# A change to a kernel

A Trainium2 kernel in raw Bass. Each change is traced through the code before it is run; then its result is given, and at the end why.

## The inputs

From the reference program:

~~~python
kernel_name = 'mk_seq_preln_d1_jaxref_r2_f092b4'
_drawn_inputs = setup_inputs
def setup_inputs(seed: int=0):
    np.random.seed(seed)
    _w = jnp.asarray
    def _L0_attn_setup():
        import jax, jax.numpy as jnp
        import numpy as np
        import math
        B, L, D, N = (8, 2048, 512, 16)
        key = jax.random.key(seed)
        k1, k2, k3, k4, k5, k6 = jax.random.split(key, 6)
        return {'x': jax.random.normal(k1, (B, L, D), dtype=jnp.float32), 'delta': jax.random.normal(k2, (D, N, 1), dtype=jnp.float32), 'alpha': jax.random.normal(k3, (D, N, 1), dtype=jnp.float32), 'beta': jax.random.normal(k4, (D, N, 1), dtype=jnp.float32), 'gamma': jax.random.normal(k5, (D, N), dtype=jnp.float32), 'omega': jax.random.normal(k6, (D,), dtype=jnp.float32)}
    _L0_attn_in = _L0_attn_setup()
    def _L0_ffn_setup():
        import jax, jax.numpy as jnp
        import numpy as np
        SL, BS, HS = (1024, 4, 512)
        FF = 2048
        E, RANK, TOPK = (8, 64, 2)
        key = jax.random.key(seed)
        ks = jax.random.split(key, 7)
        s = 0.02
        return {'x': jax.random.normal(ks[0], (SL, BS, HS), jnp.float32), 'expert_weights': jax.random.uniform(ks[1], (SL * BS, TOPK), jnp.float32), 'expert_indices': jax.random.randint(ks[2], (SL * BS, TOPK), 0, E).astype(jnp.int32), 'w1_A': jax.random.normal(ks[3], (E * RANK, HS), jnp.float32) * s, 'w1_B': jax.random.normal(ks[4], (E * RANK, FF), jnp.float32) * s, 'w2_A': jax.random.normal(ks[5], (E * RANK, FF), jnp.float32) * s, 'w2_B': jax.random.normal(ks[6], (E * RANK, HS), jnp.float32) * s}
    _L0_ffn_in = _L0_ffn_setup()
    _d = {'L0_attn_x': _L0_attn_in['x'], 'L0_attn_delta': _L0_attn_in['delta'], 'L0_attn_alpha': _L0_attn_in['alpha'], 'L0_attn_beta': _L0_attn_in['beta'], 'L0_attn_gamma': _L0_attn_in['gamma'], 'L0_attn_omega': _L0_attn_in['omega'], 'L0_ffn_expert_weights': _L0_ffn_in['expert_weights'], 'L0_ffn_expert_indices': _L0_ffn_in['expert_indices'], 'L0_ffn_w1_A': _L0_ffn_in['w1_A'], 'L0_ffn_w1_B': _L0_ffn_in['w1_B'], 'L0_ffn_w2_A': _L0_ffn_in['w2_A'], 'L0_ffn_w2_B': _L0_ffn_in['w2_B']}
    _x0 = _d['L0_attn_x']
    _d['L0_attn_x'] = jax.random.normal(jax.random.fold_in(jax.random.key(seed), 1), (8, 4096, 512), dtype=_x0.dtype)
    del _x0
    return _d
def setup_inputs(seed=0):
    import zlib
    import numpy as np
    out = dict(_drawn_inputs(seed))
    spreads = {}
    factors = {'L0_ffn_expert_weights': 8.0,
     'L0_ffn_w1_A': 8.0,
     'L0_ffn_w1_B': 8.0,
     'L0_ffn_w2_A': 8.0,
     'L0_ffn_w2_B': 8.0}
    for name, (base, spread) in spreads.items():
        noise = np.random.default_rng([zlib.crc32(name.encode()), seed]).standard_normal(out[name].shape)
        drawn = base * np.exp(spread * noise) if base else spread * noise
        out[name] = jnp.asarray(drawn.astype(out[name].dtype))
    for name, factor in factors.items():
        out[name] = (out[name] * factor).astype(out[name].dtype)
    return out
~~~

## The kernel

This version passes the check below. Parts that the changes do not touch are left out, as marked.

~~~python
from contextlib import ExitStack
import concourse.bass as bass
from concourse import mybir
F32 = mybir.dt.float32
I32 = mybir.dt.int32
ALU = mybir.AluOpType
ACT = mybir.ActivationFunctionType
AX_X = mybir.AxisListType.X
P = 128
FAR = 1e36
TINY = 1e-30
EPS = 1e-5
def wait(eng, sem, value):
    if isinstance(value, int) and value <= 0:
        return
    eng.wait_ge(sem, value)
def now(eng, *values):
    for v in values:
        if not isinstance(v, int):
            eng.compute_val(v)
def hold(eng, sem, value, met):
    now(eng, value)
    eng.wait_ge(met, 1)
    wait(eng, sem, value)
def build(nc, x, delta, alpha, beta, gamma, omega, ew, ei, w1a, w1b, w2a, w2b, out, ei_experts=8):
    B, L, D = x.shape
    N = gamma.shape[1]
    CH = L // P
    HB = P // CH
    NH = B // HB
    DG = D // P
    R = B * CH
    UC = P // N
    NU = D // UC
    UT = P // UC
    KD = 2 * UC
    NK = D // KD
    SB = KD // 2
    BT = UT // 2
    NT = NH * DG
    NB = NT * BT
    QB = UC // 2
    CR = 2 * P
    LR = 4
    LBUF = 4
    NL = P // LR
    LR2 = 4
    PIECES = 16
    PR = P // PIECES
    YP = CH // PR
    WL = 4
    ZR = P // 4
    assert UC == 8 and NH == 2 and HB * NH == B and NL % LBUF == 0
    E = ei_experts
    RANK = w1a.shape[0] // E
    T = ei.shape[0]
    TK = ei.shape[1]
    FF = w1b.shape[1]
    ER = E * RANK
    KC = D // P
    FC = FF // P
    TT = T // P
    QT = 2 * P
    NQ = (T * TK + E * (QT - 1)) // QT
    NSC = NQ * QT // P
    SL = NQ * QT
    QR = FC // 4
    NOWHERE = 1 << 20
    assert T == L and PIECES % 4 == 0
    assert TK * TT == 2 * NK and TT * 4 == P
    assert NQ % 2 == 1 and NQ >= TT + 3 and T + SL <= HB * L and LR2 * TT == P and NSC <= P
    assert T <= L and ER == D and RANK == 64 and TK == 2 and TT % 2 == 0 and FC % 4 == 0
    x_rows = x.rearrange("b (c s) d -> s (b c) d", s=P)
    o_rows = out.rearrange("b (c s) d -> s (b c) d", s=P)
    o_tok = out.rearrange("b l d -> (b l) d")
    ctx = ExitStack()
    with ctx:
        def sb(name, shape, dt=F32):
            return ctx.enter_context(nc.sbuf_tensor(name, shape, dt))
        def sem(name):
            return ctx.enter_context(nc.semaphore(name))
        taps_d = nc.dram_tensor("taps_d", [NK, SB, P + ZR, 2], F32).ap()
        decay_d = nc.dram_tensor("decay_d", [NK, P, N, KD], F32).ap()
        y_d = nc.dram_tensor("y_d", [T + 1, D], F32).ap()
        slot_d = nc.dram_tensor("slot_d", [SL, 2], F32).ap()
        xb = sb("xb", [P, 2, P, P])
        wb = sb("wb", [P, 2, SB, 2, P])
        near = sb("near", [P, 2, SB, 3, N])
        dk = sb("dk", [P, 2, N * KD])
        wide = sb("wide", [P, 2 * UC * P])
# ... lines 91 to 143 left out
        taps_in = wide[:].rearrange("p (s m) -> p s m", s=SB)
# ... lines 145 to 192 left out
        ps = ctx.enter_context(nc.psum_tensor("ps", [P, 8, 512], F32))
# ... lines 194 to 201 left out
        s_dec = sem("s_dec")
        s_tapd = [sem(f"s_tapd{k}") for k in range(2)]
        s_dk = sem("s_dk")
        s_wd = sem("s_wd")
        s_keep = sem("s_keep")
        s_load = [sem(f"s_load{k}") for k in range(LBUF)]
        s_free = sem("s_free")
        s_load2 = [sem(f"s_load2{k}") for k in range(LR2)]
        s_free2 = sem("s_free2")
        s_dv = sem("s_dv")
        s_std = sem("s_std")
        s_x = sem("s_x")
        s_w = sem("s_w")
        s_cen = sem("s_cen")
        s_rev = sem("s_rev")
        s_xn = sem("s_xn")
        s_loc = sem("s_loc")
        s_cs = sem("s_cs")
        s_tr = sem("s_tr")
        s_sh = sem("s_sh")
        s_ca = sem("s_ca")
        s_st = sem("s_st")
        s_pe = sem("s_pe")
        s_ev = sem("s_ev")
        s_out = sem("s_out")
        s_first = sem("s_first")
        s_outa = sem("s_outa")
        s_outb = sem("s_outb")
        s_copy = sem("s_copy")
        s_idx = sem("s_idx")
        s_rt = sem("s_rt")
# ... lines 233 to 242 left out
        s_w2b = sem("s_w2b")
        s_wz = sem("s_wz")
        s_pg = sem("s_pg")
        s_g = [sem(f"s_g{k}") for k in range(4)]
# ... lines 247 to 250 left out
        s_tt = sem("s_tt")
        s_xt = sem("s_xt")
        s_w1 = sem("s_w1")
        s_a = sem("s_a")
        s_at = sem("s_at")
        s_wu = [sem(f"s_wu{k}") for k in range(2)]
        s_up = sem("s_up")
# ... lines 258 to 266 left out
        NCONST = 30
        NROUTE = 47
        DV_STATS = 9
        block = ctx.enter_context(nc.Block())
        def tile_half(i):
            return (i // BT) % 2
        xb_row = xb[:].rearrange("p h a b -> p (h a) b")
        def unit_view(eng, i, k):
            row = tile_half(i) * P
            col = (i % BT) * KD + k * UC
            if not isinstance(i, int):
                row, col = eng.snap(row), eng.snap(col)
            return xb_row[:, bass.ds(row, P), bass.ds(col, UC)]
        def in_pairs(eng, n, step, later=None, lag=2):
            def pair(q):
                for k in range(2):
                    j = q * 2 + k
                    step(j, k)
                    if later is not None and not (isinstance(j, int) and j < lag):
                        later(j - lag, (k - lag) % 2)
# ... lines 287 to 293 left out
        def over_tiles(eng, tile, after_rows=None):
            tile(0, 0, True, False)
            tile(1, 1, False, True)
            tile(2, 0, False, True)
            with eng.Fori(2, TT // 2 + 1) as p:
                tile(p * 2 - 1, 1, False, True)
                tile(p * 2, 0, False, True)
            if after_rows is not None:
                after_rows()
            with eng.Fori(TT // 2 + 1, (NQ - 1) // 2) as p:
                tile(p * 2 - 1, 1, False, False)
                tile(p * 2, 0, False, False)
            tile(NQ - 2, 1, False, False)
            tile(NQ - 1, 0, False, False)
        def turn_bank(c):
            return c % 4
        def is_in(q, n):
            return not isinstance(q, int) or q < n
        def expert(eng, q):
            at = q if isinstance(q, int) else eng.snap(q)
            return eng.value_load(t_e[0:1, bass.ds(at, 1)], min_val=0, max_val=E - 1)
        def over_blocks(eng, g, step):
            step(g * NK, True, False)
            with eng.Fori(g * NK + 1, (g + 1) * NK - 1) as i:
                step(i, False, False)
            step((g + 1) * NK - 1, False, True)
        def tiles_in(i, g):
            return (i // BT) * 16 * PIECES + g * 16 * (TT - PIECES)
        @block.gpsimd
        def _(pool):
            n = 0
            def const(ins):
                nonlocal n
                n += 1
                ins.then_inc(s_const, 1)
                pool.wait_ge(s_const, n)
            const(pool.memset(om[:], 0.0))
            const(pool.memset(ident[:], 1.0))
            const(pool.affine_select(out=ident[:], in_=ident[:], compare_op=ALU.is_equal, fill=0.0,
                                     base=0, pattern=[[-1, P]], channel_multiplier=1))
            const(pool.memset(own[:], 1.0))
            const(pool.affine_select(out=own[:], in_=own[:], compare_op=ALU.is_ge, fill=0.0,
                                     base=0, pattern=[[-N, UC]], channel_multiplier=1))
            const(pool.affine_select(out=own[:], in_=own[:], compare_op=ALU.is_ge, fill=0.0,
                                     base=N - 1, pattern=[[N, UC]], channel_multiplier=-1))
            const(pool.iota(back[:], pattern=[[-1, P]], base=P - 1, channel_multiplier=0,
                            allow_small_or_imprecise_dtypes=True))
            const(pool.memset(zero, 0.0))
            const(pool.memset(eps[:], EPS))
            const(pool.memset(wide[:], 0.0))
            const(pool.memset(near[:], 0.0))
            const(pool.tensor_tensor(half[:], own[:, 0:2], own[:, 2:4], ALU.add))
            const(pool.tensor_tensor(half[:], half[:], own[:, 4:6], ALU.add))
            const(pool.tensor_tensor(half[:], half[:], own[:, 6:8], ALU.add))
            const(pool.tensor_scalar(half[:], half[:], -FAR, FAR, ALU.mult, ALU.add))
            cv = far[:, 0:CR].rearrange("p (j t) -> p j t", j=2)
            const(pool.iota(cv, pattern=[[0, 2], [1, P]], base=1, channel_multiplier=0,
                            allow_small_or_imprecise_dtypes=True))
            for j in range(2):
                const(pool.tensor_scalar(cv[:, j, :], cv[:, j, :], half[:, j:j + 1], None, ALU.max))
            const(pool.memset(far[:, CR:], float(P)))
            const(pool.memset(far[:, CR:].rearrange("p (b c) -> p b c", b=HB)[:, :, 0:1], FAR))
            const(pool.memset(shift_s[:], 0.0))
            const(pool.iota(e_of, pattern=[[1, E], [0, TT]], base=0, channel_multiplier=0,
                            allow_small_or_imprecise_dtypes=True))
            const(pool.iota(tok_of[:], pattern=[[1, TT]], base=0, channel_multiplier=TT,
                            allow_small_or_imprecise_dtypes=True))
            const(pool.memset(ones, 1.0))
            const(pool.memset(tri, 1.0))
            const(pool.affine_select(out=tri, in_=tri, compare_op=ALU.is_gt, fill=0.0,
                                     base=0, pattern=[[1, P]], channel_multiplier=-1))
            const(pool.iota(t_of, pattern=[[1, NQ], [0, E]], base=0, channel_multiplier=0,
                            allow_small_or_imprecise_dtypes=True))
            const(pool.memset(slot_init, 0.0))
            const(pool.iota(slot_init[:, :, 0], pattern=[[1, P]], base=T, channel_multiplier=P,
                            allow_small_or_imprecise_dtypes=True))
            const(pool.memset(t_e[:], 0))
            assert n == NCONST, n
            def keep(q):
                for k in range(LBUF):
                    at = q * (LBUF * LR) + k * LR
                    if not isinstance(at, int):
                        at = pool.snap(at)
                    if isinstance(q, int):
                        pool.wait_ge(s_load[k], 16 * (q + 1))
                    else:
                        hold(pool, s_load[k], 16 * (q + 1), s_const)
                    pool.tensor_copy(xb_row[:, bass.ds(at, LR), :], loadbuf[:, k, :, 0:P]).then_inc(s_keep, 1)
            keep(0)
            with pool.Fori(1, NL // LBUF) as q:
                keep(q)
            pool.wait_ge(s_rt, NROUTE)
            pool.wait_ge(s_slot0, 16)
            pool.wait_ge(s_dv, DV_STATS)
            pos_col = posi[:].rearrange("p k j -> p (k j)")
            row_col = rowf[:].rearrange("p k j w -> p (k j w)")
            def stage(i, k):
                col = 2 * i + k
                at = 2 * col
                if not isinstance(i, int):
                    col, at = pool.snap(col), pool.snap(at)
                wait(pool, s_scat[k], 16 * i)
                pool.tensor_copy(stage_p[:, k:k + 1], pos_col[:, bass.ds(col, 1)]).then_inc(s_stg, 1)
                pool.tensor_copy(stage_r[:, k, :], row_col[:, bass.ds(at, 2)]).then_inc(s_stg, 1)
            def send(i, k, final):
                hold(pool, s_stg, 2 * (2 * i + k + 1), s_const)
                pool.indirect_dma_start(
                    out=slot_d, out_offset=bass.IndirectOffsetOnAxis(ap=stage_p[:, k:k + 1], axis=0),
                    in_=stage_r[:, k, :], in_offset=None,
                    bounds_check=SL - 1, oob_is_err=False).then_inc(s_scat[k], 16)
                if not (final and k == 1):
                    stage(i if k == 0 else i + 1, 1 - k)
            def place_decays(i):
                h = i % 2
                if not isinstance(i, int):
                    h = pool.snap(h)
                dst = near[:, bass.ds(h, 1)].rearrange("p h s z n -> p (h s) z n")[:, :, 0:3:2, :]
                src = dk[:, bass.ds(h, 1)].rearrange("p h (n s d) -> p (h s) d n", s=SB, d=2)
                wait(pool, s_loc, 2 * (i - 1))
                wait(pool, s_dk, 16 * (i + 1))
                pool.tensor_copy(dst, src).then_inc(s_wd, 1)
            def scatter(q, k):
                at = q * 2 if isinstance(q, int) else pool.snap(q * 2)
                for h in range(2):
                    wait(pool, s_s[2 * (1 - k) + h], 16 * ((q + 1) // 2))
                pool.tensor_copy(pick_s[:, 2 * k:2 * k + 2], slot_s[:, bass.ds(at, 2)]).then_inc(s_pk, 1)
                hold(pool, s_pk, q + 1, s_const)
                for h in range(2):
                    hold(pool, s_ys, 2 * q + h + 1, s_const)
                    pool.indirect_dma_start(
                        out=o_tok, out_offset=bass.IndirectOffsetOnAxis(ap=pick_s[:, 2 * k + h:2 * k + h + 1], axis=0),
                        in_=route_o[:, k, h, :], in_offset=None,
                        bounds_check=B * L - 1, oob_is_err=True, compute_op=ALU.add).then_inc(s_s[2 * k + h], 16)
            def centres(g):
                def centre(i, first, final):
                    for k in range(2):
                        u = 2 * i + k
                        wait(pool, s_x, tiles_in(i, g))
                        wait(pool, s_xn, u - 1)
                        pool.tensor_tensor(cen[:, k].rearrange("p d r -> p r d"), unit_view(pool, i, k),
                                           mean[:, g * P:(g + 1) * P][:, :, None].to_broadcast([P, P, UC]),
                                           ALU.subtract).then_inc(s_cen, 1)
                        if g == 1 and first and k == 0:
                            scatter(NQ - 1, 0)
                        if k == 0:
                            place_decays(i)
                        if g == 0:
                            send(i, k, final)
                over_blocks(pool, g, centre)
# ... lines 443 to 445 left out
            def gather(q, k):
                at = q * 2 if isinstance(q, int) else pool.snap(q * 2)
                wait(pool, s_tt, 2 * (q - 1))
                for h in range(2):
                    wait(pool, s_g[2 * k + h], 16 * (q // 2))
                pool.tensor_copy(pick_g[:, 2 * k:2 * k + 2], slot_g[:, bass.ds(at, 2)]).then_inc(s_pg, 1)
                hold(pool, s_pg, q + 1, s_const)
                for h in range(2):
                    pool.indirect_dma_start(
                        out=tok_x[:, k, h, :], out_offset=None, in_=y_d,
                        in_offset=bass.IndirectOffsetOnAxis(ap=pick_g[:, 2 * k + h:2 * k + h + 1], axis=0),
                        bounds_check=T, oob_is_err=False).then_inc(s_g[2 * k + h], 16)
            def stage_up(q, e):
                col = pool.snap(e * RANK)
                wait(pool, s_a, q)
                pool.tensor_copy(w1as, w1at[:, :, bass.ds(col, RANK)]).then_inc(s_w1, 1)
            def stage_down(q, e, b):
                col = pool.snap(e * RANK)
                wait(pool, s_dn, 4 * (q - 1) + b + 1)
                dst = w2as.rearrange("p (h f) r -> p h f r", h=2)[:, :, 2 * b:2 * b + 2, :]
                src = w2at[:, :, bass.ds(col, RANK)].rearrange("p (h f) r -> p h f r", h=2)[:, :, 2 * b:2 * b + 2, :]
                pool.tensor_copy(dst, src).then_inc(s_w2, 1)
            def tile(q, k, first, rows):
                if is_in(q, NQ - 2):
                    gather(q + 2, k)
                if is_in(q, NQ - 1):
                    e = expert(pool, q + 1)
                    stage_up(q + 1, e)
                    stage_down(q + 1, e, 0)
                else:
                    pool.wait_ge(s_a, NQ)
                    pool.memset(wide[:], 0.0).then_inc(s_wz, 1)
                if not first:
                    if isinstance(q, int) and q == 1:
                        pool.wait_ge(s_copy, 64)
                        pool.wait_ge(s_outa, 16 * (PIECES // 2 - YP))
                        pool.wait_ge(s_outb, 16 * (PIECES // 2))
                    scatter(q - 1, 1 - k)
                if is_in(q, NQ - 1):
                    for b in range(1, 4):
                        stage_down(q + 1, e, b)
            pool.wait_ge(s_sf, 4)
            pool.wait_ge(s_first, 16 * YP * DG)
            pool.wait_ge(s_yz, 16)
            gather(0, 0)
            gather(1, 1)
            e = expert(pool, 0)
            pool.wait_ge(s_wc, KC)
            stage_up(0, e)
            pool.wait_ge(s_wc, KC + FC)
            for b in range(4):
                stage_down(0, e, b)
            over_tiles(pool, tile)
            pool.wait_ge(s_wz, 1)
            pool.wait_ge(s_dn, 4 * NQ)
            pool.wait_ge(s_dv, 2 * DV_STATS)
            centres(1)
        @block.sync
        def _(sp):
            def piece(g, t, j, per=PR):
                v = (t % 2) * P + j * per, g * P + j * per, (t % DG) * P
                return [a if isinstance(a, int) else sp.snap(a) for a in v]
            def load_tile(g, t, pieces, stored=None, per=PR):
                for j in pieces:
                    r0, row, d0 = piece(g, t, j, per)
                    if stored is not None:
                        y_done, o_done = stored(j)
                        wait(sp, s_first, y_done)
                        wait(sp, s_out, o_done)
                    sp.dma_start(xb_row[:, bass.ds(r0, per), :], x_rows[:, bass.ds(row, per), bass.ds(d0, P)])\
                      .then_inc(s_x, 16)
            y_rows = y_d[0:T].rearrange("(c s) d -> s c d", s=P)
            def stored(g, t):
                def until(j):
                    if g == 1:
                        return 0, 16 * (PIECES - YP) * (DG - 1) + 16 * PIECES * (t - DG) + 16 * (j + 1)
                    if j < YP:
                        return 16 * YP * t + 16 * (j + 1), 0
                    return 0, 16 * (PIECES - YP) * t + 16 * (j + 1 - YP)
                return until
            def store_tile(g, t, pieces):
                for j in pieces:
                    r0, row, d0 = piece(g, t, j)
                    if g == 0 and j < YP:
                        sp.dma_start(y_rows[:, j * PR:(j + 1) * PR, bass.ds(d0, P)],
                                     xb_row[:, bass.ds(r0, PR), :]).then_inc(s_first, 16)
                    else:
                        sp.dma_start(o_rows[:, bass.ds(row, PR), bass.ds(d0, P)],
                                     xb_row[:, bass.ds(r0, PR), :]).then_inc(s_out, 16)
# ... lines 535 to 541 left out
            sp.wait_ge(s_const, 1)
            sp.dma_start(om[0:SB // 2], omega.rearrange("(u s d) -> s u d", d=2, s=SB // 2)).then_inc(s_om, 16)
            with sp.Fori(1, NL // LBUF) as q:
                for k in range(LBUF):
# ... lines 546 to 553 left out
            sp.dma_start(slot_d.rearrange("(c p) w -> c p w", p=P), slot_init).then_inc(s_slot0, 16)
            sp.dma_start(y_d[T:T + 1].rearrange("a (p z) -> (a p) z", z=4 * ZR),
                         zero[0:D // (4 * ZR)].rearrange("p a z -> p (a z)")).then_inc(s_yz, 16)
            sp.dma_start(taps_d.rearrange("k s i d -> (k s) i d")[:, P:P + ZR, :]
                         .rearrange("(a p) i d -> p a (i d)", p=P), zero).then_inc(s_tab, 16)
            sp.wait_ge(s_tab, 16)
            sp.wait_ge(s_keep, NL)
            for k in range(2):
                sp.wait_ge(s_tapd[k], 16 * (NK // 2))
            sp.wait_ge(s_dec, 16 * NK)
            def load_weights(i):
                kb, h = i % NK, i % 2
                if not isinstance(i, int):
                    kb, h = sp.snap(kb), sp.snap(h)
                row = taps_d[bass.ds(kb, 1)].rearrange("k s i d -> k (s i d)")
                dec = decay_d[bass.ds(kb, 1)].rearrange("k s n d -> (k s) (n d)")
                loads, turned, placed = 16 * WL * i, 2 * i, i - 1
                kept = 16 * i
                now(sp, loads, turned, placed, kept)
                wait(sp, s_w, loads)
                wait(sp, s_rev, turned)
                for s0 in range(0, P, P // 4):
                    reach = P - s0
                    src = bass.AP(row.tensor, row.offset + s0 * 2,
                                  [[2, P // 4], [2 * (P + ZR), SB], [1, 2 * reach]])
                    sp.dma_start(taps_in[s0:s0 + P // 4, :, 0:2 * reach], src).then_inc(s_w, 16)
                wait(sp, s_wd, placed)
                wait(sp, s_dk, kept)
                sp.dma_start(dk[:, bass.ds(h, 1)].rearrange("p h m -> p (h m)"), dec).then_inc(s_dk, 16)
            weights = [(load1a, w1a.rearrange("(m p) d -> p m d", p=P))]
            weights += [(load2a[:, m, :], w2a[m * P:(m + 1) * P, :]) for m in range(KC)]
            def tile(g, t, first, final):
                for b in range(BT):
                    if not (first and g == 1 and b < 1):
                        load_weights(t * BT + b)
                    if b == 1 and not first:
                        wait(sp, s_ev, UT * t)
                    for j in range(2 * PIECES * (b - 1) // (BT - 1), 2 * PIECES * b // (BT - 1)):
                        if first and 0 <= j < PIECES:
                            load_tile(g, t + 1, [j])
                        elif not first and 0 <= j < PIECES:
                            store_tile(g, t - 1, [j])
                        elif PIECES <= j < 2 * PIECES and not first and not final:
                            load_tile(g, t + 1, [j - PIECES], stored(g, t - 1))
                    if final and g == 0 and 4 <= b < 4 + len(weights):
                        if b == 4:
                            sp.wait_ge(s_out, 16 * (PIECES - YP) * t)
                            sp.wait_ge(s_first, 16 * YP * t)
                        for dst, src in weights[2 * (b - 4):2 * (b - 3)]:
                            sp.dma_start(dst, src).then_inc(s_wl, 16)
            def tiles(g):
                t0 = g * DG
                tile(g, t0, True, False)
                with sp.Fori(t0 + 1, t0 + DG - 1) as t:
                    tile(g, t, False, False)
                tile(g, t0 + DG - 1, False, True)
            tiles(0)
            for k in range(2):
                sp.wait_ge(s_scat[k], 16 * NK)
            sp.dma_start(slots_l[:], slot_d.rearrange("(c p) w -> c p w", p=P)).then_inc(s_slots, 16)
            sp.wait_ge(s_ev, UT * DG)
            store_tile(0, DG - 1, range(YP))
            def up_load(q, k):
                row = sp.snap(expert(sp, q) * RANK)
                wait(sp, s_up, 4 * (q - 1))
                for h in range(2):
                    sp.dma_start(w1bs[h * RANK:(h + 1) * RANK, k, :],
                                 w1b[bass.ds(row, RANK), h * (FF // 2):(h + 1) * (FF // 2)]).then_inc(s_wu[k], 16)
            r0, d0 = ((DG - 1) % 2) * P, (DG - 1) * P
            for j in range(YP, PIECES):
                sp.dma_start(o_rows[:, j * PR:(j + 1) * PR, d0:d0 + P], xb_row[:, r0 + j * PR:r0 + (j + 1) * PR, :])\
                  .then_inc(s_outa if j < PIECES // 2 else s_outb, 16)
                if j == PIECES // 2 - 1:
                    up_load(0, 0)
# ... lines 628 to 633 left out
                  .then_inc(s_w2b, 16)
            sp.wait_ge(s_first, 16 * YP * DG)
            for j in range(4):
                rows = slice(j * (T // 4), (j + 1) * (T // 4))
                sp.dma_start(o_tok[rows, :], y_d[rows, :]).then_inc(s_copy, 16)
            sp.wait_ge(s_wt, KC + FC)
            load_tile(1, DG, [0, 1], per=P // TT)
            with sp.Fori(1, TT // 2) as p:
                for k in range(2):
                    up_load(p * 2 + k, k)
                    load_tile(1, DG, [p * 2 + k], per=P // TT)
            with sp.Fori(TT // 2, (NQ - 1) // 2) as p:
                for k in range(2):
                    up_load(p * 2 + k, k)
            up_load(NQ - 1, 0)
            sp.wait_ge(s_wz, 1)
            load_weights(NK)
            sp.wait_ge(s_dv, 2 * DV_STATS)
            sp.wait_ge(s_wo, 2 * NQ)
            tiles(1)
            sp.wait_ge(s_ev, UT * NT)
            store_tile(1, NT - 1, range(PIECES))
            for k in range(2):
                for h in range(2):
                    sp.wait_ge(s_s[2 * k + h], 16 * ((NQ + 1 - k) // 2))
            sp.wait_ge(s_copy, 64)
            sp.wait_ge(s_outa, 16 * (PIECES // 2 - YP))
            sp.wait_ge(s_out, 16 * (PIECES - YP) * (DG - 1) + 16 * PIECES * DG)
        @block.scalar
        def _(act):
            act.wait_ge(s_par, 64)
# ... lines 665 to 669 left out
            def table(i, h):
                ii = i if isinstance(i, int) else act.snap(i)
                wait(act, s_tap, i - 1)
                for k in range(2):
                    col = 2 * i + k
                    col = col if isinstance(col, int) else act.snap(col)
                    act.activation(own_coef[:, 2 * h + k, :], own[:], ACT.Copy, scale=coef[:, bass.ds(col, 1)])
                    act.activation(decay[:, 2 * h + k, :], back[:], ACT.Exp, scale=rate[:, bass.ds(col, 1)])\
                       .then_inc(s_exp, 1)
            def decays_out(i, h):
                ii = i if isinstance(i, int) else act.snap(i)
                dst = decay_d[bass.ds(ii, 1)].rearrange("k s n d -> s k (n d)")
                src = decays[:, bass.ds(ii, 1)].rearrange("p k n d -> p k (n d)")
                wait(act, s_cp, i + 1)
                act.dma_start(dst, src).then_inc(s_dec, 16)
                act.dma_start(taps_d[bass.ds(ii, 1), :, 0:P, :].rearrange("z (k s) i d -> s (z k) (i d)", k=2),
                              turned_taps[:, h].rearrange("p k i d -> p k (i d)")).then_inc(s_tapd[h], 16)
            def table_out(i, h):
# ... lines 688 to 692 left out
                for k in range(2):
                    act.activation(turned_taps[:, h, k].rearrange("p i d -> p d i"),
                                   ps[0:SB // 2, 4 * h, 2 * k * P:2 * (k + 1) * P].rearrange("p (d i) -> p d i", d=2),
                                   ACT.Copy)
                    dst = decays[:, bass.ds(ii, 1), :, k * UC:(k + 1) * UC].rearrange("p k n d -> p (k n) d")
                    ins = act.activation(dst.rearrange("p n d -> p d n"),
                                         ps[:, 4 * h + 1, k * P:(k + 1) * P]
                                         .rearrange("p (d n) -> p d n", d=UC), ACT.Copy)
                ins.then_inc(s_cp, 1)
            act.wait_ge(s_const, NCONST)
            in_pairs(act, NK, table, table_out, lag=1)
            def deviations(g):
                act.wait_ge(s_dv, (g + 1) * DV_STATS - 1)
                act.activation(rstd[:, g * P:(g + 1) * P], var[:, g * P:(g + 1) * P], ACT.Sqrt,
                               bias=eps[:, 0:1]).then_inc(s_std, 1)
            decays_out(NK - 1, 1)
            deviations(0)
            def steps(i, first, final):
                for k in range(2):
                    u = 2 * i + k
                    col = 2 * (i % NK) + k
                    if not isinstance(i, int):
                        col = act.snap(col)
                    wait(act, s_pe, QB * (u - 1))
                    act.activation(carry[:, k, 0:CR + P], far[:], ACT.Exp, scale=rate[:, bass.ds(col, 1)])\
                       .then_inc(s_ca, 1)
                    wait(act, s_cs, u + 1)
                    wait(act, s_st, u - 1)
                    act.activation(shift_s[:, k, :, 1:CH],
                                   ps[:, QB * k, 2 * P:3 * P]
                                   .rearrange("p (b c) -> p b c", b=HB)[:, :, 0:CH - 1],
                                   ACT.Copy, scale=coef[:, bass.ds(col, 1)]).then_inc(s_sh, 1)
                    if not final:
                        reverse(i + 1, k)
            def reverse(i, k):
                h = i % 2
                if not isinstance(i, int):
                    h = act.snap(h)
                pairs = slice(k * QB, (k + 1) * QB)
                dst = wb[:, bass.ds(h, 1)].rearrange("p h s d m -> p (h s) d m")[:, pairs]
                src = taps_in[:, pairs].rearrange("p s (m d) -> p s d m", d=2)[:, :, :, ::-1]
                wait(act, s_w, 16 * WL * (i + 1))
                wait(act, s_loc, 2 * (i - 1))
                act.activation(dst, src, ACT.Copy).then_inc(s_rev, 1)
            def reversed_first(g):
                for k in range(2):
                    reverse(g * NK, k)
            act.wait_ge(s_rt, NROUTE)
            reversed_first(0)
            over_blocks(act, 0, steps)
            def weights_out(c0, c1):
                for c in range(c0, c1):
                    dst = w1at[:, c, :] if c < KC else w2at[:, c - KC, :]
                    act.wait_ge(s_wt, c + 1)
                    act.activation(dst, ps[:, turn_bank(c), :], ACT.Copy).then_inc(s_wc, 1)
            weights_out(0, KC)
            def turned(q):
                for h in range(2):
                    wait(act, s_tt, 2 * q + h + 1)
                    act.activation(tok_t[:, 2 * h:2 * h + 2, :].rearrange("p c t -> p (c t)"), ps[:, 6 + h, :],
                                   ACT.Copy)\
                       .then_inc(s_xt, 1)
            def deviation(q, k):
                wait(act, s_tv, 2 * q + 2)
                act.activation(tstd[:, k, :], tmean[:, k, :, 1], ACT.Sqrt, bias=eps[:, 0:1]).then_inc(s_ts, 1)
            def gelu_table():
                act.activation(spare[:], eps[:], ACT.Gelu)
            def load2(n, i):
                at = P + n
                if not isinstance(n, int):
                    at = act.snap(at)
                wait(act, s_free2, n - LR2 + 1)
                act.dma_start(ring2[:, i], x_rows[:, bass.ds(at, 1), :].rearrange("s r d -> s (r d)"))\
                   .then_inc(s_load2[i], 16)
            def tile(q, k, first, rows):
                for b in range(4):
                    wait(act, s_up, 4 * q + b + 1)
                    wait(act, s_dn, 4 * q + b - 1)
                    act.activation(act_h[:, b % 2].rearrange("p f t -> p (f t)"),
# ... lines 772 to 797 left out
        def _(dve):
            stats1 = wb_row[:, KC * ER:KC * ER + 6 * P].rearrange("p (r f) -> p r f", f=6)
            def row_stats(q):
                for k in range(LBUF):
                    wait(dve, s_load[k], 16 * (q + 1))
                    for r in range(LR):
                        at = q * (LBUF * LR) + k * LR + r
                        if not isinstance(q, int):
                            at = dve.snap(at)
                        ins = dve.bn_stats(stats1[:, bass.ds(at, 1), :].rearrange("p a b -> p (a b)"),
                                           loadbuf[:, k, r, :])
                    ins.then_inc(s_free, 1)
            def row_stats_rest():
                with dve.Fori(3, NL // LBUF) as q:
                    row_stats(q)
                dve.wait_ge(s_free, NL)
            def row_stats2(n, i):
                at = n if isinstance(n, int) else dve.snap(n)
                wait(dve, s_load2[i], 16 * (n // LR2 + 1))
                dve.bn_stats(stats2[:, bass.ds(at, 1), :].rearrange("p a b -> p (a b)"),
                             ring2[:, i, :]).then_inc(s_free2, 1)
            def statistics(g, st_of):
                n = g * DV_STATS
                def chain(ins):
                    nonlocal n
                    n += 1
                    ins.then_inc(s_dv, 1)
                    dve.wait_ge(s_dv, n)
# ... lines 826 to 856 left out
                def rt(ins):
                    nonlocal n
                    n += 1
                    ins.then_inc(s_rt, 1)
                    dve.wait_ge(s_rt, n)
                def over_e(ap):
                    return ap[:, :, None].to_broadcast([P, E, TT])
                def over_t(ap):
                    return ap[:, None, :].to_broadcast([P, E, TT])
# ... lines 866 to 916 left out
            def stage(g, i, k):
                u = 2 * i + k
                wait(dve, s_loc, u - 1)
                wait(dve, s_cen, u + 1)
                dve.tensor_tensor(xn[:, k], cen[:, k],
                                  rstd[:, g * P:(g + 1) * P][:, None, :].to_broadcast([P, UC, P]),
                                  ALU.mult).then_inc(s_xn, 1)
            def add(i, k):
                u = 2 * i + k
                view = unit_view(dve, i, k)
                wait(dve, s_pe, QB * (u + 1))
                view = view.rearrange("p r (b d) -> p r b d", d=2)
                dve.tensor_tensor(view, view, ps[:, QB * k:QB * k + QB, 0:2 * P]
                                  .rearrange("p b (d r) -> p r b d", d=2), ALU.add).then_inc(s_ev, 1)
            def steps(g, i, first, final):
                for k in range(2):
                    u = 2 * i + k
# ... lines 934 to 936 left out
                    wait(dve, s_ca, u + 1)
                    wait(dve, s_pe, QB * (u - 1))
                    dve.tensor_tensor_scan(state[:, k, :], carry[:, k, CR:CR + P],
                                           shift_s[:, k].rearrange("p b c -> p (b c)"), 0.0,
# ... lines 941 to 953 left out
            def token_stats(q, k):
                for h in range(2):
                    wait(dve, s_g[2 * k + h], 16 * (q // 2 + 1))
                    dve.bn_stats(tstat[:, k, h, :], tok_x[:, k, h, :]).then_inc(s_ch, 1)
                for h in range(2):
                    hold(dve, s_ch, 3 * q + h + 1, s_const)
                    dve.bn_aggr(tmean[:, k, h, :], tstat[:, k, h, :]).then_inc(s_tv, 1)
            def normal(q, k, h):
                if h == 0:
                    wait(dve, s_ts, q + 1)
                    dve.reciprocal(trstd[:, k, :], tstd[:, k, :]).then_inc(s_ch, 1)
                wait(dve, s_ch, 3 * q + 3)
                x = tok_x[:, k, h, :]
                dve.tensor_scalar(x, x, tmean[:, k, h, 0:1], trstd[:, k, h:h + 1],
                                  ALU.subtract, ALU.mult).then_inc(s_tn, 1)
            def rank_in_half(q):
                wait(dve, s_a, q + 1)
                for h in range(2):
                    for m in range(2):
                        dve.tensor_copy(route_a[m * RANK:(m + 1) * RANK, h * P:(h + 1) * P],
                                        ps[h * RANK:(h + 1) * RANK, 5, 0:P]).then_inc(s_at, 1)
            def rank_out(q):
                wait(dve, s_dn, 4 * (q + 1))
                dve.tensor_copy(route_y, ps[:, 4, 0:P]).then_inc(s_yt, 1)
            def weigh(q, k, h):
                col = 2 * q + h
                col = col if isinstance(col, int) else dve.snap(col)
                wait(dve, s_s[2 * k + h], 16 * (q // 2))
                wait(dve, s_wo, 2 * (q + 1))
                dve.tensor_scalar(route_o[:, k, h, :], ps[:, 6 + h, :], slot_w[:, bass.ds(col, 1)], None, ALU.mult)\
                   .then_inc(s_ys, 1)
            def stage_out(q):
                col = dve.snap(expert(dve, q) * D)
                wait(dve, s_wo, 2 * q)
                dve.tensor_copy(w2bs, w2bd[:, bass.ds(col, D)]).then_inc(s_w3, 1)
            def tile(q, k, first, rows):
                if not first:
                    rank_out(q - 1)
# ... lines 992 to 1016 left out
            def spread():
                dve.wait_ge(s_free2, P)
                statistics(1, stats2)
# ... lines 1020 to 1026 left out
        def _(pe):
# ... lines 1028 to 1035 left out
            def table(i, h):
                wait(pe, s_cp, i - 1)
                for k in range(2):
                    u = 2 * i + k
                    wait(pe, s_exp, u + 1)
                    col = u if isinstance(u, int) else pe.snap(u)
                    o = ps[0:SB // 2, 4 * h, 2 * k * P:2 * (k + 1) * P].rearrange("p (d i) -> p d i", d=2)
                    for d in range(2):
                        pe.matmul(o[:, d, :], own_coef[:, 2 * h + k, d::2], decay[:, 2 * h + k, :],
                                  start=(k == 0 and d == 0), stop=False, skip_group_check=True)
                    pe.matmul(o[:, :, P - 1], ident[:, 0:SB // 2],
                              om[:, bass.ds(col, 1), :].rearrange("p u d -> p (u d)"),
                              start=False, stop=True, skip_group_check=True)
                    ins = pe.transpose(ps[:, 4 * h + 1, k * P:(k + 1) * P], decay[:, 2 * h + k, :], ident[:])
                ins.then_inc(s_tap, 1)
            in_pairs(pe, NK, table)
            pe.wait_ge(s_cp, NK)
            def chunk(i, k, h):
                u = 2 * i + k
                wait(pe, s_xn, u + 1)
                if k == 0:
                    wait(pe, s_wd, i + 1)
                wait(pe, s_ev, u - 1)
                for d in range(2):
                    for b in range(QB):
                        ins = pe.matmul(ps[b * 2 * N:(b + 1) * 2 * N, QB * k, 2 * P:3 * P],
                                        near[:, h, k * QB + b, d:d + 2, :].rearrange("p z n -> p (z n)"),
                                        xn[:, k, 2 * b + d, :], start=(d == 0), stop=(d == 1),
                                        skip_group_check=True)
                ins.then_inc(s_cs, 1)
            def local(i, k, h):
                wait(pe, s_rev, 2 * i + k + 1)
                for b in (1, 2, 3, 0):
                    if b == 0:
                        wait(pe, s_sh, 2 * i + k + 1)
                    for d in range(2):
                        ins = pe.matmul(ps[:, QB * k + b, d * P:(d + 1) * P], wb[:, h, k * QB + b, d, :],
                                        xn[:, k, 2 * b + d, :], start=(b > 0 and d == 0), stop=False,
                                        skip_group_check=True)
                ins.then_inc(s_loc, 1)
            def between(i, k):
                u = 2 * i + k
                wait(pe, s_st, u + 1)
                for d in range(2):
                    for b in range(QB):
                        rows = slice(b * 2 * N, (b + 1) * 2 * N)
                        ins = pe.matmul(ps[:, QB * k + b, d * P:(d + 1) * P], carry[rows, k, d * P:(d + 1) * P],
                                        state[rows, k, :], start=False, stop=True, skip_group_check=True)
                        if d == 1:
                            ins.then_inc(s_pe, 1)
            def steps(i, h, first):
                for k in range(2):
                    if isinstance(i, int) and i == NK and k == 1:
                        pe.wait_ge(s_ys, 2 * NQ)
                    chunk(i, k, h)
                    if not (first and k == 0):
                        between(i if k == 1 else i - 1, 1 - k)
                    local(i, k, h)
            def over_halves(g):
                steps(g * NK, 0, True)
                with pe.Fori(g * NK // 2, (g + 1) * NK // 2 - 1) as p:
                    steps(p * 2 + 1, 1, False)
                    steps(p * 2 + 2, 0, False)
                steps((g + 1) * NK - 1, 1, False)
            over_halves(0)
            between(NK - 1, 1)
            pe.wait_ge(s_ev, UT * DG)
            pe.wait_ge(s_wl, 16 * (1 + KC))
            def turn_weights(c0, c1):
                for c in range(c0, c1):
                    wait(pe, s_wc, c - 3)
                    for m in range(KC):
                        src = load1a[:, m, c * P:(c + 1) * P] if c < KC \
                            else load2a[:, m, (c - KC) * P:(c - KC + 1) * P]
                        ins = pe.transpose(ps[:, turn_bank(c), m * P:(m + 1) * P], src, ident[:])
                    ins.then_inc(s_wt, 1)
# ... lines 1112 to 1118 left out
            def turn(q, k):
                wait(pe, s_tn, 2 * q + 2)
                wait(pe, s_ys, 2 * (q - 1))
                for c in range(KC):
                    for h in range(2):
                        o = (c % 2) * QT + h * P
                        ins = pe.transpose(ps[:, 6 + c // 2, o:o + P], tok_x[:, k, h, c * P:(c + 1) * P], ident[:])
                    if c % 2 == 1:
                        ins.then_inc(s_tt, 1)
            def rank(q):
                wait(pe, s_w1, q + 1)
                wait(pe, s_at, 4 * q)
                for c in range(KC):
                    if c % 2 == 0:
                        wait(pe, s_xt, 2 * q + c // 2 + 1)
                    for h in range(2):
                        ins = pe.matmul(ps[h * RANK:(h + 1) * RANK, 5, 0:P], w1as[:, c, :],
                                        tok_t[:, c, h * P:(h + 1) * P],
                                        start=(c == 0), stop=(c == KC - 1), skip_group_check=True)
                ins.then_inc(s_a, 1)
            def up(q, k, b):
                if b == 0:
# ... lines 1141 to 1143 left out
                for f in range(2):
                    for h in range(2):
                        half_rows = slice(h * RANK, (h + 1) * RANK)
                        c = 2 * b + f
                        ins = pe.matmul(ps[:, 2 * (b % 2) + h, f * QT:(f + 1) * QT],
                                        w1bs[half_rows, k, c * P:(c + 1) * P], route_a[half_rows, :],
                                        start=True, stop=True)
                ins.then_inc(s_up, 1)
            def down(q, b):
                wait(pe, s_ge, 4 * q + b + 1)
                wait(pe, s_w2, 4 * q + b + 1)
                if b == 0:
                    wait(pe, s_yt, q)
                for f in range(4):
                    for h in range(2):
                        ins = pe.matmul(ps[h * RANK:(h + 1) * RANK, 4, 0:P],
                                        w2as[:, (f // 2) * (FC // 2) + 2 * b + f % 2, :],
                                        act_h[:, b % 2, f, h * P:(h + 1) * P], start=(b == 0 and f == 0),
                                        stop=(b == 3 and f == 3), skip_group_check=True)
                ins.then_inc(s_dn, 1)
            def widen(q):
                wait(pe, s_yt, q + 1)
                wait(pe, s_w3, q + 1)
                for h in range(2):
                    rows = slice(h * RANK, (h + 1) * RANK)
                    pe.matmul(ps[:, 6 + h, :], route_y[rows, :], w2bs[rows, :], start=True, stop=True)\
                      .then_inc(s_wo, 1)
            def tile(q, k, first, rows):
                up(q, k, 0)
                up(q, k, 1)
# ... lines 1174 to 1191 left out
_INS = ["L0_attn_x", "L0_attn_delta", "L0_attn_alpha", "L0_attn_beta", "L0_attn_gamma", "L0_attn_omega",
        "L0_ffn_expert_weights", "L0_ffn_expert_indices", "L0_ffn_w1_A", "L0_ffn_w1_B", "L0_ffn_w2_A",
        "L0_ffn_w2_B"]
def kernel(**inputs):
# ... lines 1196 to 1201 left out
    for name in _INS:
        a = _np.ascontiguousarray(inputs[name])
        arrays[name] = a
        args.append(nc.dram_tensor(name, a.shape, _mybir.dt.from_np(a.dtype), kind="ExternalInput").ap())
    shape = inputs["L0_attn_x"].shape
    args.append(nc.dram_tensor("out", shape, F32, kind="ExternalOutput").ap())
# ... lines 1208 to 1211 left out
~~~

## The check

Each version is built for the chip and then run in the instruction-level simulator with its race detector on. The run must end, and the outputs must be finite and agree with the reference within bounds. A version can fail by a data race, a semaphore race, a deadlock, NaN or inf, wrong values, a read of memory that it has not written, or a refusal by the build. The simulator fills memory that was never written with NaN and refuses most reads of bytes that still belong to an earlier tile.

## Change 1, to the kernel above

~~~diff
--- before.py
+++ after.py
@@ -48,7 +48,6 @@
     PIECES = 16
     PR = P // PIECES
     YP = CH // PR
-    WL = 4
     ZR = P // 4
     assert UC == 8 and NH == 2 and HB * NH == B and NL % LBUF == 0
     E = ei_experts
@@ -214,6 +213,7 @@
         s_w = sem("s_w")
         s_cen = sem("s_cen")
         s_rev = sem("s_rev")
+        s_low = sem("s_low")
         s_xn = sem("s_xn")
         s_loc = sem("s_loc")
         s_cs = sem("s_cs")
@@ -340,7 +340,7 @@
                             allow_small_or_imprecise_dtypes=True))
             const(pool.memset(zero, 0.0))
             const(pool.memset(eps[:], EPS))
-            const(pool.memset(wide[:], 0.0))
+            const(pool.memset(wb[:, 0, :, :, 0:2 * ZR], 0.0))
             const(pool.memset(near[:], 0.0))
             const(pool.tensor_tensor(half[:], own[:, 0:2], own[:, 2:4], ALU.add))
             const(pool.tensor_tensor(half[:], half[:], own[:, 4:6], ALU.add))
@@ -382,9 +382,12 @@
             keep(0)
             with pool.Fori(1, NL // LBUF) as q:
                 keep(q)
+            def clear(h):
+                pool.memset(wb[:, h, :, :, 0:2 * ZR], 0.0).then_inc(s_wz, 1)
             pool.wait_ge(s_rt, NROUTE)
             pool.wait_ge(s_slot0, 16)
             pool.wait_ge(s_dv, DV_STATS)
+            clear(1)
             pos_col = posi[:].rearrange("p k j -> p (k j)")
             row_col = rowf[:].rearrange("p k j w -> p (k j w)")
             def stage(i, k):
@@ -473,8 +476,8 @@
                     stage_up(q + 1, e)
                     stage_down(q + 1, e, 0)
                 else:
-                    pool.wait_ge(s_a, NQ)
-                    pool.memset(wide[:], 0.0).then_inc(s_wz, 1)
+                    pool.wait_ge(s_w1, NQ)
+                    clear(0)
                 if not first:
                     if isinstance(q, int) and q == 1:
                         pool.wait_ge(s_copy, 64)
@@ -496,7 +499,8 @@
             for b in range(4):
                 stage_down(0, e, b)
             over_tiles(pool, tile)
-            pool.wait_ge(s_wz, 1)
+            pool.wait_ge(s_up, 4 * NQ)
+            clear(1)
             pool.wait_ge(s_dn, 4 * NQ)
             pool.wait_ge(s_dv, 2 * DV_STATS)
             centres(1)
@@ -567,16 +571,13 @@
                     kb, h = sp.snap(kb), sp.snap(h)
                 row = taps_d[bass.ds(kb, 1)].rearrange("k s i d -> k (s i d)")
                 dec = decay_d[bass.ds(kb, 1)].rearrange("k s n d -> (k s) (n d)")
-                loads, turned, placed = 16 * WL * i, 2 * i, i - 1
+                loads, turned, placed = 16 * i, 2 * i, i - 1
                 kept = 16 * i
                 now(sp, loads, turned, placed, kept)
                 wait(sp, s_w, loads)
                 wait(sp, s_rev, turned)
-                for s0 in range(0, P, P // 4):
-                    reach = P - s0
-                    src = bass.AP(row.tensor, row.offset + s0 * 2,
-                                  [[2, P // 4], [2 * (P + ZR), SB], [1, 2 * reach]])
-                    sp.dma_start(taps_in[s0:s0 + P // 4, :, 0:2 * reach], src).then_inc(s_w, 16)
+                src = bass.AP(row.tensor, row.offset, [[2, ZR], [2 * (P + ZR), SB], [1, 2 * P]])
+                sp.dma_start(taps_in[0:ZR], src).then_inc(s_w, 16)
                 wait(sp, s_wd, placed)
                 wait(sp, s_dk, kept)
                 sp.dma_start(dk[:, bass.ds(h, 1)].rearrange("p h m -> p (h m)"), dec).then_inc(s_dk, 16)
@@ -646,7 +647,7 @@
                 for k in range(2):
                     up_load(p * 2 + k, k)
             up_load(NQ - 1, 0)
-            sp.wait_ge(s_wz, 1)
+            sp.wait_ge(s_a, NQ)
             load_weights(NK)
             sp.wait_ge(s_dv, 2 * DV_STATS)
             sp.wait_ge(s_wo, 2 * NQ)
@@ -722,21 +723,37 @@
                                    ps[:, QB * k, 2 * P:3 * P]
                                    .rearrange("p (b c) -> p b c", b=HB)[:, :, 0:CH - 1],
                                    ACT.Copy, scale=coef[:, bass.ds(col, 1)]).then_inc(s_sh, 1)
+                    if first and k == 0:
+                        act.wait_ge(s_wz, 1 if i == 0 else 3)
                     if not final:
                         reverse(i + 1, k)
-            def reverse(i, k):
+                    if k == 0:
+                        lower(i, 1)
+                    elif not final:
+                        lower(i + 1, 0)
+            def taps_of(i, k):
                 h = i % 2
                 if not isinstance(i, int):
                     h = act.snap(h)
-                pairs = slice(k * QB, (k + 1) * QB)
-                dst = wb[:, bass.ds(h, 1)].rearrange("p h s d m -> p (h s) d m")[:, pairs]
-                src = taps_in[:, pairs].rearrange("p s (m d) -> p s d m", d=2)[:, :, :, ::-1]
-                wait(act, s_w, 16 * WL * (i + 1))
+                return wb[:, bass.ds(h, 1)].rearrange("p h s d m -> p (h s) d m")[:, k * QB:(k + 1) * QB]
+            def reverse(i, k):
+                dst = taps_of(i, k)
+                src = taps_in[0:ZR, k * QB:(k + 1) * QB].rearrange("p s (m d) -> p s d m", d=2)[:, :, :, ::-1]
+                wait(act, s_w, 16 * (i + 1))
                 wait(act, s_loc, 2 * (i - 1))
-                act.activation(dst, src, ACT.Copy).then_inc(s_rev, 1)
+                act.activation(dst[0:ZR], src, ACT.Copy)
+                act.activation(dst[ZR:2 * ZR, :, :, ZR:P], src[:, :, :, 0:P - ZR], ACT.Copy).then_inc(s_rev, 1)
+            def lower(i, k):
+                taps = taps_of(i, k)
+                wait(act, s_rev, 2 * i + k + 1)
+                act.activation(taps[2 * ZR:P, :, :, 2 * ZR:P], taps[0:2 * ZR, :, :, 0:2 * ZR], ACT.Copy)\
+                   .then_inc(s_low, 1)
             def reversed_first(g):
+                if g == 1:
+                    act.wait_ge(s_wz, 2)
                 for k in range(2):
                     reverse(g * NK, k)
+                lower(g * NK, 0)
             act.wait_ge(s_rt, NROUTE)
             reversed_first(0)
             over_blocks(act, 0, steps)
@@ -1064,7 +1081,7 @@
                                         skip_group_check=True)
                 ins.then_inc(s_cs, 1)
             def local(i, k, h):
-                wait(pe, s_rev, 2 * i + k + 1)
+                wait(pe, s_low, 2 * i + k + 1)
                 for b in (1, 2, 3, 0):
                     if b == 0:
                         wait(pe, s_sh, 2 * i + k + 1)
~~~

### Trace

**Step 1. The diff, hunk by hunk.**
- `WL = 4` goes: the taps load becomes one DMA, not four.
- `s_low` is a new semaphore.
- The constant `memset(wide[:], 0.0)` becomes a memset of `wb[:, 0, :, :, 0:64]`.
- Pool gains `clear(h)`, which zeroes columns 0..63 of half `h` of `wb` and increments `s_wz`. `clear(1)` follows the waits on `s_rt`, `s_slot0` and `s_dv`.
- In the last FFN tile, the wait `s_a >= NQ` plus the `wide` memset become `s_w1 >= NQ` plus `clear(0)`.
- After `over_tiles`, the wait on `s_wz` becomes `s_up >= 4*NQ` plus `clear(1)`.
- `load_weights` loads partitions 0..31 of `taps_in` only, counting 16 per load.
- SP waits on `s_a >= NQ` instead of `s_wz >= 1` before `load_weights(NK)`.
- ACT's `steps` waits on `s_wz` and calls `lower`; `reverse` becomes two activations; `lower` copies inside `wb`; `reversed_first(1)` waits `s_wz >= 2`.
- PE's `local` waits on `s_low` instead of `s_rev`.

**Step 2. Sizes.** L=4096 and D=512 give CH=32, HB=4, DG=4, UC=8, UT=16, NK=32, SB=8, BT=8, QB=4, ZR=32. T=4096 and E=8 give NQ = (8192+2040)//256 = 39. `wb` holds 4096 floats per partition, 2048 per half.

**Step 3. Does the new load stay in bounds and give the right values?** The source is `[[2, ZR], [2 * (P + ZR), SB], [1, 2 * P]]`. The largest element is 31*2 + 7*320 + 255 = 2557, and one `kb` row holds 8*160*2 = 2560. The destination `taps_in[0:ZR]` is 32x8x256, an equal count. `taps_in[p, s, 2m+d]` is tap index p+m, at most 158; indices 128..159 are the zero padding stored through `zero`. Only these 32 partitions of `wide` are read by `reverse`, in all 256 columns, so the removed memset of `wide` leaves no unwritten read in the new tap path.

**Step 4. Is the matrix the same?** Formerly wb[p, m] = tap[p+127-m], zero where p-m is positive.
- Rows 0..31: the first activation copies the reversed source whole, giving tap[p+127-m].
- Rows 32..63, columns 32..127: `src[:, :, :, 0:P - ZR]` gives tap[p'+127-(m-32)] with p = p'+32, which is tap[p+127-m].
- Rows 64..127, columns 64..127: `taps[0:2 * ZR, :, :, 0:2 * ZR]` shifts both coordinates by 64, so p-m is unchanged.
- Left over: rows 32..63 in columns 0..31 and rows 64..127 in columns 0..63. Both lie in the cleared columns 0..63, and neither `reverse` nor `lower` writes them later. The zeros therefore last through all 32 blocks.

**Step 5. Legality.** The activations have a partition dim and three free dims, as the old `reverse` did. Start partitions are 0, 32 and 64 with 32, 32 and 64 partitions. DVE's `route_a` copies already move data between partition halves; the Trainium skill does not forbid differing input and output starts on ScalarE. Pool's memset touches SBUF only. The negative step on `m` existed before.

**Step 6. Counts of `s_low`.** `reversed_first(0)` emits reverse(0,0), reverse(0,1), lower(0,0): count 1. Block 0, k=0: reverse(1,0), lower(0,1): count 2. k=1: reverse(1,1), lower(1,0): count 3. A middle block i=10 gives lower(10,1), count 22, then lower(11,0), count 23. Block 31 gives only lower(31,1), count 64. `reversed_first(1)` gives lower(32,0), count 65. Each equals the `2*i + k + 1` that PE waits for.

**Step 7. Can PE and ACT lock?** `local(0,1)` needs count 2, which follows reverse(1,0) on ACT. It also needs `s_sh >= 2`, already behind reverse(1,0) in the old order, so no new dependency arises there. reverse(i+1,0) needs `s_loc >= 2*i`, meaning local(i-1,1), issued by PE before local(i,0). SP's load 1 needs `s_w >= 16`, met by load 0, and `s_rev >= 2`, met by `reversed_first(0)`. No cycle.

**Step 8. Is `lower` ordered against readers and writers?** reverse(i,k) waits `s_loc >= 2*(i-1)`, so PE has finished local(i-2,1) on that half. `lower` comes later on ACT and waits `s_rev >= 2*i + k + 1`, so it reads completed rows. The increment sits on the second activation; ScalarE's queue is strict FIFO, and `table` likewise increments after its second activation. SP overwrites `taps_in` only after `s_rev`, and `lower` does not read `taps_in`, so that release is not early.

**Step 9. `s_wz`.** It has one incrementing engine in the printed lines. Initial clear(1) makes 1; clear(0) in `tile(NQ - 1, ...)` makes 2, once, since `is_in(q, NQ-1)` fails only for q=38; the later clear(1) makes 3. ACT waits 1 before reverse(1,0), 2 before reverse(32,0), 3 before reverse(33,0). Half 0's first clear is covered by ACT's `s_const >= NCONST`. PE inherits the order through `s_low`.

**Step 10. Do clears hit live data?** `stats1` starts at column KC*ER = 2048 of `wb_row`, taken as a flat view of `wb`, hence half 1. Pool's wait for `s_dv >= DV_STATS` covers it. The aliases of `w1at`, `w1bs`, `e_of`, `tri` and routing scratch are in lines left out. `w1at` needs 4*512 = 2048 floats and `w1bs` 2*1024 = 2048, each exactly a half, and the waits on `s_w1` and `s_up` match their last readers. That placement is an inference.

**Step 11. Could scratch dirty half 0 after its early memset?** ACT waits `s_rt >= NROUTE` before reversed_first(0), which could guard routing scratch in half 0, or scratch in `carry`, which `steps` also writes. `e_of`, `tri` and `t_of` are filled after the memset. If they lay in half 0, its lower triangle would be wrong. No printed line puts them there, and `stats1` alone is visible in `wb`. This stays an open risk, not a finding.

**Step 12. FFN end.** SP's `s_a >= NQ` is the wait that formerly stood before the `wide` memset, so load 32 enters `wide` with the same protection. Pool's `s_up >= 4*NQ` needs PE's last `up`; Pool has by then issued every `gather`, `stage_up` and `stage_down`, and its next wait, on `s_dn`, is later still. `clear(0)`, which makes `s_wz >= 2`, adds only the wait `s_w1 >= NQ` to Pool's earlier ones. No cycle appears.

**Step 13. Weighing.** The matrix, counts and orders agree. The riskiest new access is PE's read of cleared columns that nothing rewrites; in half 0 the constant memset and `clear(0)` with `act.wait_ge(s_wz, 2)` close it, provided that unseen aliases leave half 0 alone before block 0. The forecast is a pass, with that alias as the main doubt; wrong values would be the likeliest failure.

Verdict before the run: it passes the check (chance of passing: 73 in 100).

### Result

The version passed the check.

## Why change 1 passed

A near version failed with a data race:

~~~text
RaceCondition: Single-core race (core 0)
WRITE(dk) without proper synchronization with prior op WRITE(dk) which is Pool instruction #772, but this WRITE is only synchronized with Pool instructions through #765. The current op is SDMA packets on HWDGE queue of SP (qSPDynamicHW) engines 0,1,2,3,4,5,6,7,8,9,10,11,12,13,14,15 (#341 on engine 0).
Prior Instruction I-1126 :  PL TensorCopy out=[dt.float32@dk_set:[[512, 128], [1, 256]]] in=[dt.float32@wb_set:R[Pool_tmp_1131][[4096, 128], [512, 4], [1, 64]]]  update:S[s_w1]++1
[cut]
~~~

From that version to this one:

~~~diff
--- before.py
+++ after.py
@@ -648,5 +648,5 @@
                     up_load(p * 2 + k, k)
             up_load(NQ - 1, 0)
-            sp.wait_ge(s_tt, 2 * NQ)
+            sp.wait_ge(s_a, NQ)
             load_weights(NK)
             sp.wait_ge(s_dv, 2 * DV_STATS)
~~~

The easiest place to break was the handover before `load_weights(NK)`. The old SP wait `s_wz >= 1` was met only after Pool had waited `s_a >= NQ`. Removing the `wide` memset takes that cover away unless SP takes the wait over itself, and `sp.wait_ge(s_a, NQ)` does so.

The near version waited for `s_tt >= 2 * NQ`, which counts only PE's transposes. Its message pairs SP's write of `dk` with Pool instruction #772, a TensorCopy (I-1126) into `dk_set` from `wb_set` that updates `s_w1`. In the code that is `stage_up`, so `w1as` lies in `dk`: 256 floats per partition, the size of the half 0 that load 32 fills. SP was ordered with Pool only through #765.

With `s_a`, the chain is complete: `rank(q)` waits `s_w1 >= q + 1`, reads `w1as`, and increments `s_a`. Hence `s_a >= 39` means that the last staging copy is written and its last read is finished. `load_weights` has its own waits on `s_wd` and `s_dk`, but at load 32 they count first-phase work and do not cover `stage_up`.

The deciding rule, that a write needs an order after earlier writes of the same bytes, comes from the message; the chain comes from the code. A chip run is not run.

The trace in hindsight. Steps 4, 6, 8 and 9 carry the matrix and the counts, and they recount correctly. Step 12 found the deciding wait, yet argued only that load 32 "enters `wide` with the same protection". It missed that the same call also writes `dk`, where `w1as` lies, which is the risk that the near run exposes. Step 13 named a different riskiest access, the cleared columns.

Steps 10, 11 and 13 rested on left-out aliases. The message confirms that `w1at` lies in `wb`; the place of `w1bs` stays likely only. The pass settles, for the simulator, step 11's doubt that scratch might dirty half 0.

To carry over. When a memset that carried a semaphore is removed, list every buffer that the waiting call goes on to write, `dk` as well as `wide` here, and check that the replacement wait follows the last reader and writer of each.
